# A change to a kernel

A Trainium2 kernel in Tile. Each change is traced through the code before it is run; then its result is given, and at the end why.

## The inputs

From the reference program:

~~~python
kernel_name = 'mk_gps_d1_gnn_r8_d37a01'
~~~

The reference program's inputs, by name, type and shape:

~~~text
x: float32 [6250, 256]
src: int32 [100000]
dst: int32 [100000]
L0_gnn_W_w: float32 [256, 256]
L0_gnn_W_b: float32 [256]
L0_gnn_a_w: float32 [512]
L0_gnn_a_b: float32 [1]
L0_mix_Wq: float32 [256, 256]
L0_mix_Wkv: float32 [512, 256]
L0_mix_Wproj: float32 [256, 256]
L0_mix_bproj: float32 [256]
L0_ffn_router_w: float32 [8, 256]
L0_ffn_w1: float32 [8, 256, 256]
L0_ffn_b1: float32 [8, 256]
L0_ffn_w2: float32 [8, 256, 256]
L0_ffn_b2: float32 [8, 256]
~~~

## The kernel

This version passes the check below. Parts that the changes do not touch are left out, as marked.

~~~python
import struct
from contextlib import ExitStack
import concourse.bass as bass
import concourse.tile as tile
from concourse import mybir
from concourse.masks import make_identity
from concourse._compat import with_exitstack
F32 = mybir.dt.float32
F16 = mybir.dt.float16
BF16 = mybir.dt.bfloat16
I32 = mybir.dt.int32
I16 = mybir.dt.int16
# ... lines 13 to 15 left out
AX = mybir.AxisListType
PSUM = bass.MemoryType.PSUM
DRAM = bass.MemoryType.DRAM
P = 128
N = 6250
D = 256
E = 100000
H = 8
NX = 8
NT = (N + P - 1) // P
NP = NT * P
CH = 17
CAP = CH * P
SLOTS = P * 1024
KB = 0x3C000000
PADSRC = 7000
RW = 516
RF = RW // 2
GR = 4
TILE_GROUPS = [list(range(g, min(g + GR, NT))) for g in range(0, NT, GR)]
def bits_to_float(b):
    return struct.unpack("<f", struct.pack("<I", b))[0]
def rows_of(t):
    return min(P, N - t * P)
@with_exitstack
def gps_kernel(ctx: ExitStack, tc: tile.TileContext, x, src, dst, W_w, W_b, a_w, a_b,
               Wq, Wkv, Wproj, bproj, router_w, w1, b1, w2, b2, out):
    nc = tc.nc
    V, S, G, T, SP = nc.vector, nc.scalar, nc.gpsimd, nc.tensor, nc.sync
    cpool = ctx.enter_context(tc.tile_pool(name="const", bufs=1))
    dpool = ctx.enter_context(tc.tile_pool(name="dram", bufs=1, space=DRAM))
    def const(shape, dt, name):
        return cpool.tile(shape, dt, name=name, tag=name)
    table = dpool.tile([NP, RF], F32, name="table")
    keys_d = dpool.tile([SLOTS], I32, name="keys_d")
    srcs_d = dpool.tile([SLOTS], I16, name="srcs_d")
    x2p_d = [dpool.tile([len(g) * P, D], F32, name=f"x2p_d{i}") for i, g in enumerate(TILE_GROUPS)]
    ident = const([P, P], F32, "ident")
    make_identity(nc, ident)
    ident16 = const([P, P], F16, "ident16")
    V.tensor_copy(ident16, ident)
    ones = const([P, P], F32, "ones")
    V.memset(ones, 1.0)
    ones16 = const([P, P], F16, "ones16")
    V.memset(ones16, 1.0)
    mhalf = const([P, GR], F32, "mhalf")
    V.memset(mhalf, -0.5)
    iota_sc = const([P, P, CH], F16, "iota_sc")
    G.iota(iota_sc, pattern=[[1, P], [0, CH]], base=0, channel_multiplier=0,
           allow_small_or_imprecise_dtypes=True)
    nid = const([P, NT], F32, "nid")
    G.iota(nid, pattern=[[P, NT]], base=0, channel_multiplier=1,
           allow_small_or_imprecise_dtypes=True)
    frd = const([P, NT, 2], F32, "frd")
    frm = const([P, NT, 4], BF16, "frm")
    st_i = const([1, NT + 1], I32, "st_i")
    shift = const([P, 1], F32, "shift")
    w1h = const([P, 2, NX, D], F16, "w1h")
    w1l = const([P, 2, NX, D], F16, "w1l")
    w2h = const([P, 2, NX, D], F16, "w2h")
    w2l = const([P, 2, NX, D], F16, "w2l")
    rwh = const([P, 2, NX], F16, "rwh")
    rwl = const([P, 2, NX], F16, "rwl")
    b1t = const([P, 2, NX], F32, "b1t")
    b2s = const([3 * NX, D], F16, "b2s")
    def split(hi, lo, v):
        S.copy(hi, v)
        V.tensor_tensor(lo, v, hi, op=ALU.subtract)
    with ExitStack() as pro:
        wp = pro.enter_context(tc.tile_pool(name="pro", bufs=1))
        rp = pro.enter_context(tc.tile_pool(name="prot", bufs=2))
        srt_ps = pro.enter_context(tc.tile_pool(name="srtp", bufs=1, space=PSUM))
        pps = pro.enter_context(tc.tile_pool(name="pps", bufs=1, space=PSUM))
        sI = wp.tile([125, 800], I32, name="sI")
        SP.dma_start(out=sI, in_=src.rearrange("(p c) -> p c", p=125))
        dI = wp.tile([125, 800], I32, name="dI")
        S.dma_start(out=dI, in_=dst.rearrange("(p c) -> p c", p=125))
        K0 = wp.tile([P, 1024], F32, name="K0")
        G.memset(K0, bits_to_float(KB | (PADSRC << 13)))
        V.tensor_scalar(sI, sI, 13, KB, op0=ALU.logical_shift_left, op1=ALU.bitwise_or)
        V.tensor_tensor(K0[:125, :800].bitcast(I32), sI, dI, op=ALU.bitwise_or)
        def load_T(dst_h, dst_l, w, rows):
            for r in range(0, rows, P):
                wt = rp.tile([P, D], F32, name="wt", tag="xn")
                SP.dma_start(out=wt, in_=w[r:r + P, :])
                for kc in range(2):
                    p = pps.tile([P, 512], F32, name="p_wt", tag="xt")
                    T.transpose(p[:, :P], wt[:, kc * P:(kc + 1) * P], ident)
                    if dst_l is None:
                        S.copy(dst_h[:, kc, r:r + P], p[:, :P])
                    else:
                        split(dst_h[:, kc, r:r + P], dst_l[:, kc, r:r + P], p[:, :P])
# ... lines 108 to 111 left out
        SP.dma_start(out=we[:, :, :D], in_=W_w.rearrange("(k p) o -> p k o", p=P))
        acol = wp.tile([P, 4], F32, name="acol")
        with nc.allow_non_contiguous_dma(reason="a_w by column"):
            SP.dma_start(out=acol, in_=a_w.rearrange("(j p) -> p j", p=P))
        wwt = wp.tile([P, 2, D], F32, name="wwt")
        load_T_tmp = wwt
        for r in range(2):
            for kc in range(2):
                p = pps.tile([P, 512], F32, name="p_wt", tag="xt")
                T.transpose(p[:, :P], we[:, r, kc * P:(kc + 1) * P], ident)
                S.copy(load_T_tmp[:, kc, r * P:(r + 1) * P], p[:, :P])
        for r in range(2):
            p = pps.tile([P, 512], F32, name="p_wt", tag="xt")
            for kc in range(2):
                T.matmul(p[:, :2], wwt[:, kc, r * P:(r + 1) * P], acol[:, kc::2],
                         start=(kc == 0), stop=(kc == 1))
            S.copy(we[:, r, D:], p[:, :2])
        split(weh, wel, we)
        be = wp.tile([1, NW], F32, name="be")
        SP.dma_start(out=be[:, :D], in_=W_b[None, :])
        bcol = wp.tile([P, 2], F32, name="bcol")
        ab = wp.tile([1, 1], F32, name="ab")
        with nc.allow_non_contiguous_dma(reason="bias by column"):
            SP.dma_start(out=bcol, in_=W_b.rearrange("(k p) -> p k", p=P))
            SP.dma_start(out=ab, in_=a_b[None, :])
        p = pps.tile([P, 512], F32, name="p_wt", tag="xt")
        for kc in range(2):
            T.matmul(p[0:1, :2], bcol[:, kc:kc + 1], acol[:, kc::2], start=(kc == 0), stop=(kc == 1))
        S.copy(be[:, D:], p[0:1, :2])
        V.tensor_tensor(be[:, D + 1:], be[:, D + 1:], ab, op=ALU.add)
        def bias_rows(b, w, name):
# ... lines 143 to 145 left out
            SP.dma_start(out=two[0:1, :], in_=hl[:, 0, :])
            SP.dma_start(out=two[1:2, :], in_=hl[:, 1, :])
# ... lines 148 to 158 left out
        SP.dma_start(out=bp, in_=bproj[None, :])
        bp2 = bias_rows(bp, D, "bp2")
        xT = wp.tile([P, 4, NP], F16, name="xT")
        def load_x(g):
            xt = rp.tile([P, GR, D], F32, name="xt", tag="big")
            full = [t for t in g if rows_of(t) == P]
            if full:
                n = len(full)
                SP.dma_start(out=xt[:, :n, :],
                             in_=x[full[0] * P:(full[0] + n) * P, :].rearrange("(n p) d -> p n d", p=P))
            for i, t in enumerate(g):
                r = rows_of(t)
                if r < P:
                    G.memset(xt[:, i, :], 0.0)
                    SP.dma_start(out=xt[:r, i, :], in_=x[t * P:t * P + r, :])
            return xt
        def mm3(ps, lh, w_h, w_l, last):
            k = 0
            for kc in range(2):
                for a, b in ((lh[kc], w_h), (lh[2 + kc], w_h), (lh[kc], w_l)):
                    T.matmul(ps, a, b[:, kc, :], start=(k == 0), stop=(k == 5 and last))
                    k += 1
        def elu_exp(ps):
            neg_ = rp.tile([P, D], F32, name="eneg")
            S.activation(neg_, ps, AF.Relu, scale=-1.0)
            e_ = rp.tile([P, D], F32, name="eexp")
            S.activation(e_, neg_, AF.Exp, scale=-1.0)
            return e_
        ctx_ps = pps.tile([P, 512], F32, name="ctx_ps", tag="ctx")
        def project(g):
            xt = load_x(g)
            n = len(g)
            st = rp.tile([P, GR, 6], F32, name="bst")
            mv = rp.tile([P, GR, 2], F32, name="bmv")
            rstd = rp.tile([P, GR], F32, name="rstd")
            nmr = rp.tile([P, GR], F32, name="nmr")
            for i in range(n):
                V.bn_stats(st[:, i, :], xt[:, i, :])
                V.bn_aggr(mv[:, i, :], st[:, i, :])
            G.tensor_scalar(rstd[:, :n], mv[:, :n, 1], 1e-5, None, op0=ALU.add)
            G.tensor_tensor(rstd[:, :n], rstd[:, :n], mhalf[:, :n], op=ALU.pow)
            G.tensor_tensor(nmr[:, :n], mv[:, :n, 0], rstd[:, :n], op=ALU.mult)
            G.tensor_scalar(nmr[:, :n], nmr[:, :n], -1.0, None, op0=ALU.mult)
            rt32 = rp.tile([P, GR, RF], F32, name="rt32")
            rt = rt32.bitcast(F16)
            G.memset(rt[:, :, D:D + 2], 1.0)
            for i, t in enumerate(g):
                c0 = t * P
                r = rows_of(t)
                xn = rp.tile([P, D], F32, name="xn", tag="xn")
                S.activation(xn, xt[:, i, :], AF.Identity, scale=rstd[:, i:i + 1], bias=nmr[:, i:i + 1])
                cat = rp.tile([P, 2, D], F16, name="cat", tag="cat")
                S.activation(cat[:, 0, :], xt[:, i, :], AF.Identity, scale=rstd[:, i:i + 1], bias=nmr[:, i:i + 1])
                G.tensor_tensor(cat[:, 1, :], xn, cat[:, 0, :], op=ALU.subtract)
                SP.dma_start(out=xT[:, :, c0:c0 + P], in_=cat.rearrange("p a d -> p (a d)"), transpose=True)
                lh = [xT[:, j, c0:c0 + P] for j in range(4)]
                pw = pps.tile([P, 512], F32, name="p_wh", tag="wh")
                mm3(pw[:, :NW], lh, weh, wel, False)
                T.matmul(pw[:, :NW], ones16[0:2, :], be2, start=False, stop=True)
                w32 = rp.tile([P, NW], F32, name="w32")
                S.copy(w32, pw[:, :NW])
                S.copy(rt[:, i, :D], pw[:, :D])
                G.tensor_tensor(rt[:, i, D + 4:RW], w32[:, :D], rt[:, i, :D], op=ALU.subtract)
                G.tensor_copy(frd[:, t, :], w32[:, D:])
                G.tensor_copy(rt32[:, i, P + 1:P + 2], w32[:, D:D + 1])
# ... lines 224 to 227 left out
                V.scalar_tensor_tensor(k1, pk[:, :D], 0.0, ek, op0=ALU.max, op1=ALU.add)
                v1 = rp.tile([P, D], F32, name="v1", tag="v1")
                S.copy(v1, pk[:, D:])
                for hh in range(2):
                    cs = slice(hh * P, (hh + 1) * P)
                    T.matmul(ctx_ps[:, cs], v1[:r, cs], k1[:r, cs], start=(t == 0 and hh == 0), stop=False)
                T.matmul(ctx_ps[:, 2 * P:2 * P + D], ones[:r, :], k1[:r, :], start=False, stop=(t == NT - 1))
            SP.dma_start(out=table[g[0] * P:(g[0] + n) * P, :].rearrange("(n p) w -> p n w", p=P),
                         in_=rt32[:, :n, :])
        for g in TILE_GROUPS:
            project(g)
        for dh, dl, w in ((w1h, w1l, w1), (w2h, w2l, w2)):
            for e in range(0, NX, 2):
                ws = rp.tile([P, 2, 2, D], F32, name="ws", tag="big")
                for kc in range(2):
                    SP.dma_start(out=ws[:, kc, :, :], in_=w[e:e + 2, kc * P:(kc + 1) * P, :].rearrange("e p f -> p e f"))
                G.tensor_copy(dh[:, :, e:e + 2, :], ws)
                G.tensor_tensor(dl[:, :, e:e + 2, :], ws, dh[:, :, e:e + 2, :], op=ALU.subtract)
        rws = wp.tile([NX, D], F32, name="rws")
        SP.dma_start(out=rws, in_=router_w)
        for kc in range(2):
            p = pps.tile([P, 512], F32, name="p_wt", tag="xt")
            T.transpose(p[:, :NX], rws[:, kc * P:(kc + 1) * P], ident[:NX, :NX])
            split(rwh[:, kc, :], rwl[:, kc, :], p[:, :NX])
        with nc.allow_non_contiguous_dma(reason="b1 by column"):
            for kc in range(2):
                SP.dma_start(out=b1t[:, kc, :], in_=b1[:, kc * P:(kc + 1) * P].rearrange("e p -> p e"))
        b2f = wp.tile([3 * NX, D], F32, name="b2f")
        for j in range(3):
            SP.dma_start(out=b2f[j * NX:(j + 1) * NX, :], in_=b2)
        b2h = wp.tile([3 * NX, D], F16, name="b2h")
        S.copy(b2h, b2f)
        b2l = wp.tile([3 * NX, D], F16, name="b2l")
        V.tensor_tensor(b2l, b2f, b2h, op=ALU.subtract)
        SP.dma_start(out=b2s[0:2 * NX, :], in_=b2h[0:2 * NX, :])
        SP.dma_start(out=b2s[2 * NX:, :], in_=b2l[2 * NX:, :])
        ksum = wp.tile([P, D], F32, name="ksum")
        S.copy(ksum, ctx_ps[:, 2 * P:])
        rks = wp.tile([P, D], F32, name="rks")
        V.tensor_scalar(rks, ksum, 1e-30, None, op0=ALU.max)
        V.reciprocal(rks, rks)
        ctxT = wp.tile([P, 2, P], F32, name="ctxT")
        G.memset(ctxT, 0.0)
        for hh in range(2):
            for j in range(4):
                b = slice(j * 32, (j + 1) * 32)
                c = slice(hh * P + j * 32, hh * P + (j + 1) * 32)
                V.tensor_tensor(ctxT[b, hh, b], ctx_ps[b, c], rks[b, c], op=ALU.mult)
        mph = wp.tile([P, 2, D], F16, name="mph")
        mpl = wp.tile([P, 2, D], F16, name="mpl")
        for hh in range(2):
            p = pps.tile([P, 512], F32, name="p_wt", tag="xt")
            T.matmul(p[:, :D], ctxT[:, hh, :], wpt[:, hh, :], start=True, stop=True)
            split(mph[:, hh, :], mpl[:, hh, :], p[:, :D])
        def mix(gi, g):
            n = len(g)
            xt = load_x(g)
            x2 = rp.tile([P, GR, D], F32, name="x2s")
            den = rp.tile([P, GR, H], F32, name="den")
            qks = []
            for i, t in enumerate(g):
# ... lines 289 to 293 left out
                V.scalar_tensor_tensor(q1, pq[:, :D], 0.0, eq, op0=ALU.max, op1=ALU.add)
                qk = rp.tile([P, D], F32, name="qk", bufs=GR)
                G.tensor_tensor(qk, q1, ksum, op=ALU.mult)
                V.tensor_reduce(den[:, i, :], qk.rearrange("p (h d) -> p h d", h=H), axis=AX.X, op=ALU.add)
                qks.append(qk)
            V.tensor_scalar(den[:, :n, :], den[:, :n, :], 1e-6, None, op0=ALU.max)
            V.reciprocal(den[:, :n, :], den[:, :n, :])
            for i, t in enumerate(g):
                q2 = rp.tile([P, D], F32, name="q2", tag="k1")
                G.tensor_tensor(q2.rearrange("p (h d) -> p h d", h=H), qks[i].rearrange("p (h d) -> p h d", h=H),
                                den[:, i, :].unsqueeze(2).to_broadcast([P, H, D // H]), op=ALU.mult)
                cat = rp.tile([P, 2, D], F16, name="cat", tag="cat")
                S.copy(cat[:, 0, :], q2)
                G.tensor_tensor(cat[:, 1, :], q2, cat[:, 0, :], op=ALU.subtract)
                qT = rp.tile([P, 4, P], F16, name="qT")
                SP.dma_start(out=qT, in_=cat.rearrange("p a d -> p (a d)"), transpose=True)
                po = pps.tile([P, 512], F32, name="p_o", tag="wh")
                mm3(po[:, :D], [qT[:, j, :] for j in range(4)], mph, mpl, False)
                T.matmul(po[:, :D], ones16[0:2, :], bp2, start=False, stop=True)
                V.tensor_tensor(x2[:, i, :], po[:, :D], xt[:, i, :], op=ALU.add)
            SP.dma_start(out=x2p_d[gi].rearrange("(n p) d -> p n d", p=P), in_=x2[:, :n, :])
        for gi, g in enumerate(TILE_GROUPS):
            mix(gi, g)
        with tc.high_priority():
            sgi = wp.tile([P, 8], I32, name="sgi")
            sg = wp.tile([P, 10], F32, name="sg")
            ip = wp.tile([P, 1], I32, name="ip")
            G.iota(ip, pattern=[[0, 1]], base=0, channel_multiplier=1)
            for c in range(7):
                V.tensor_scalar(sgi[:, c:c + 1], ip, c, 3, op0=ALU.logical_shift_right, op1=ALU.bitwise_and)
            V.tensor_scalar(sgi[:, 7:8], ip, 1, None, op0=ALU.bitwise_and)
            V.tensor_copy(sg[:, 0:8], sgi)
            V.tensor_scalar(sg[:, 0:7], sg[:, 0:7], -1.5, None, op0=ALU.add)
            V.tensor_tensor(sg[:, 0:7], sg[:, 0:7], sg[:, 0:7], op=ALU.mult)
            V.tensor_scalar(sg[:, 0:7], sg[:, 0:7], 1.0, None, op0=ALU.is_gt)
            V.tensor_scalar(sg[:, 0:7], sg[:, 0:7], 2.0, -1.0, op0=ALU.mult, op1=ALU.add)
            V.tensor_scalar(sg[:, 8:9], sg[:, 7:8], -2.0, 1.0, op0=ALU.mult, op1=ALU.add)
            V.tensor_scalar(sg[:, 9:10], sg[:, 7:8], 2.0, -1.0, op0=ALU.mult, op1=ALU.add)
            def neg(v, s=-1.0):
                V.tensor_scalar(v, v, s, None, op0=ALU.mult)
            def stage(d, s_, w, in_psum):
                sv = s_.rearrange("p (g two s) -> p g two s", two=2, s=w)
                dv = d.rearrange("p (g two s) -> p g two s", two=2, s=w)
                hi = sv[:, :, 1, :]
                if in_psum:
                    up = rp.tile([P, 512], F32, name="srtu")
                    uv = up.rearrange("p (g s) -> p g s", s=w)
                    S.copy(uv, hi)
                    hi = uv
                V.tensor_tensor(dv[:, :, 0, :], sv[:, :, 0, :], hi, op=ALU.min)
                V.tensor_tensor(dv[:, :, 1, :], sv[:, :, 0, :], hi, op=ALU.max)
            def swap_layout(s_):
                ps = srt_ps.tile([P, 1024], F32, name="srtp", tag="srtp")
                for j in range(8):
                    T.transpose(ps[:, j * P:(j + 1) * P], s_[:, j * P:(j + 1) * P], ident)
                return ps
            cur = rp.tile([P, 1024], F32, name="srt")
            V.tensor_copy(cur, K0)
            for k in range(1, 18):
                b = 1 << (k - 1)
                ps = False
                if k == 1:
                    neg(cur.rearrange("p (g two s) -> p g two s", two=2, s=2)[:, :, 1, :])
                elif k <= 9:
                    neg(cur.rearrange("p (g s) -> p g s", s=4 * b)[:, :, b:3 * b])
                elif k == 10:
                    neg(cur[:, :512], sg[:, 8:9])
                    neg(cur[:, 512:], sg[:, 9:10])
                else:
                    neg(cur, sg[:, k - 11:k - 10])
                if k >= 11:
                    w = 1 << (k - 11)
                    cur = swap_layout(cur)
                    ps = True
                    while w >= 1:
                        d = rp.tile([P, 1024], F32, name="srt")
                        stage(d, cur, w, ps)
                        cur, ps = d, False
                        w //= 2
                    cur = swap_layout(cur)
                    ps = True
                w = 1 << (min(k, 10) - 1)
                while w >= 1:
                    d = rp.tile([P, 1024], F32, name="srt")
                    stage(d, cur, w, ps)
                    cur, ps = d, False
                    w //= 2
            SP.dma_start(out=keys_d.rearrange("(p c) -> p c", p=P), in_=cur.bitcast(I32))
            s32 = wp.tile([P, 1024], I32, name="s32")
            V.tensor_scalar(s32, cur.bitcast(I32), 13, 0x1FFF, op0=ALU.logical_shift_right, op1=ALU.bitwise_and)
            s16 = wp.tile([P, 1024], I16, name="s16")
            V.tensor_copy(s16, s32)
            SP.dma_start(out=srcs_d.rearrange("(p c) -> p c", p=P), in_=s16)
        cnt = wp.tile([P, NT + 1], F32, name="cnt")
        negb = wp.tile([P, NT + 1], F32, name="negb")
        for t in range(NT + 1):
            G.memset(negb[:, t:t + 1], -bits_to_float(KB | (t * P << 13)) if t == 0 else
                     -bits_to_float((KB | (t * P << 13)) - 1))
        for t in range(1, NT + 1):
            sgn = rp.tile([P, 800], BF16, name="sgn")
            S.activation(sgn[:125], K0[:125, :800], AF.Sign, bias=negb[:125, t:t + 1], scale=1.0,
                         accum_out=cnt[:125, t:t + 1])
        V.memset(cnt[:, 0:1], 800.0)
        cps = pps.tile([P, 512], F32, name="cps", tag="xt")
        T.matmul(cps[0:1, :NT + 1], ones[:125, 0:1], cnt[:125, :], start=True, stop=True)
        V.tensor_scalar(st_i, cps[0:1, :NT + 1], -0.5, 0.5 * E, op0=ALU.mult, op1=ALU.add)
        V.tensor_copy(frm[:, :, 0], frd[:, :, 1])
        fra = wp.tile([P, NT], F32, name="fra")
        V.tensor_tensor(fra, frd[:, :, 1], frm[:, :, 0], op=ALU.subtract)
        V.tensor_copy(frm[:, :, 1], fra)
        V.tensor_tensor(fra, fra, frm[:, :, 1], op=ALU.subtract)
        V.tensor_copy(frm[:, :, 2], fra)
        mn = wp.tile([P, 1], F32, name="mn")
        V.tensor_reduce(mn, frd[:, :, 0], axis=AX.X, op=ALU.min)
        p = pps.tile([P, 512], F32, name="p_wt", tag="xt")
        T.transpose(p[0:1, :P], mn, ident)
        mn1 = wp.tile([1, 1], F32, name="mn1")
        V.tensor_reduce(mn1, p[0:1, :P], axis=AX.X, op=ALU.min)
        V.tensor_scalar(mn1, mn1, -1.0, 1.0, op0=ALU.mult, op1=ALU.add)
        p = pps.tile([P, 512], F32, name="p_wt", tag="xt")
        T.matmul(p[:, 0:1], ones[0:1, :], mn1, start=True, stop=True)
        V.tensor_copy(shift, p[:, 0:1])
# ... lines 416 to 629 stand in the diff
def kernel(**inputs):
    import numpy as _np
    import concourse.bacc as _bacc
    import concourse.tile as _tile
    from concourse import mybir as _mybir
    from concourse.bass_utils import run_bass_kernel_spmd as _run
    nc = _bacc.Bacc("TRN2", target_bir_lowering=False, num_devices=1)
    arrays, args = {}, []
    for name in _INS:
        a = _np.ascontiguousarray(inputs[name])
        arrays[f"in_{name}_dram"] = a
        args.append(nc.dram_tensor(f"in_{name}_dram", a.shape, _mybir.dt.from_np(a.dtype), kind="ExternalInput").ap())
    for i, (shape, dtype) in enumerate(_OUTS):
        dt = _mybir.dt.from_np(_np.dtype(dtype))
        args.append(nc.dram_tensor(f"out_{i}_dram", shape, dt, kind="ExternalOutput").ap())
    with _tile.TileContext(nc) as tc:
        gps_kernel(tc, *args)
    r = _run(nc, [arrays], core_ids=[0])
    got = tuple(r.results[0][f"out_{i}_dram"] for i in range(len(_OUTS)))
    return got[0]
~~~

## The check

Each version is built for the chip and then run in the instruction-level simulator with its race detector on. The run must end, and the outputs must be finite and agree with the reference within bounds. A version can fail by a data race, a semaphore race, a deadlock, NaN or inf, wrong values, a read of memory that it has not written, or a refusal by the build. The simulator fills memory that was never written with NaN and refuses most reads of bytes that still belong to an earlier tile. Tile gives a tile its slot at its first write; tiles of one tag take their slots in the order in which the code first writes them, while other ready work may be reordered; a deadlock over slots is found when the kernel is built.

## Change 1, to the kernel above

~~~diff
--- before.py
+++ after.py
@@ -416,214 +416,409 @@
     gp = ctx.enter_context(tc.tile_pool(name="gp", bufs=3))
     mp = ctx.enter_context(tc.tile_pool(name="mp", bufs=2))
     ps1 = ctx.enter_context(tc.tile_pool(name="ps1", bufs=1, space=PSUM))
+    nid_e = const([P, NX], F32, "nid_e")
+    G.iota(nid_e, pattern=[[1, NX]], base=0, channel_multiplier=0, allow_small_or_imprecise_dtypes=True)
+    def row(v):
+        return v.unsqueeze(1).to_broadcast([P, P, CH])
+    A = {}
+    M = {}
+    def keys(t):
+        a = A[t] = {}
+        reg = SP.value_load(st_i[0:1, t:t + 1], min_val=0, max_val=E)
+        key = mp.tile([P, CH], I32, name="key", bufs=3)
+        SP.dma_start(out=key, in_=keys_d[bass.ds(reg, CAP)].rearrange("(p c) -> p c", p=P))
+        a["srow"] = mp.tile([P, CAP], I16, name="srow", bufs=2)
+        SP.dma_start(out=a["srow"], in_=srcs_d[bass.ds(reg, CAP)].partition_broadcast(P))
+        a["x2"] = mp.tile([P, D], F32, name="x2", bufs=4)
+        SP.dma_start(out=a["x2"], in_=x2p_d[t // GR][(t % GR) * P:(t % GR + 1) * P, :])
+        a["key"] = key
+    def index(t):
+        a = A[t]
+        a["di"] = mp.tile([P, CH], I32, name="di", bufs=3)
+        V.tensor_scalar(a["di"], a["key"], 0x1FFF, None, op0=ALU.bitwise_and)
+        si = mp.tile([P, CH], I32, name="si", bufs=2)
+        V.tensor_scalar(si, a["key"], 13, 0x1FFF, op0=ALU.logical_shift_right, op1=ALU.bitwise_and)
+        a["sl"] = mp.tile([P, CH], F16, name="sl", bufs=4)
+        V.tensor_scalar(a["sl"], si, float(-t * P), None, op0=ALU.add)
     def gather(t):
-        reg = SP.value_load(st_i[0:1, t:t + 1], min_val=0, max_val=E)
-        key = mp.tile([P, CH], I32, name="key", bufs=4)
-        SP.dma_start(out=key, in_=keys_d[bass.ds(reg, CAP)].rearrange("(p c) -> p c", p=P))
-        srow = mp.tile([P, CAP], I16, name="srow", bufs=2)
-        SP.dma_start(out=srow, in_=srcs_d[bass.ds(reg, CAP)].partition_broadcast(P))
-        di = mp.tile([P, CH], I32, name="di", bufs=4)
-        V.tensor_scalar(di, key, 0x1FFF, None, op0=ALU.bitwise_and)
-        si = mp.tile([P, CH], I32, name="si", bufs=4)
-        V.tensor_scalar(si, key, 13, 0x1FFF, op0=ALU.logical_shift_right, op1=ALU.bitwise_and)
-        sl = mp.tile([P, CH], F16, name="sl", bufs=4)
-        V.tensor_scalar(sl, si, float(-t * P), None, op0=ALU.add)
-        gt = gp.tile([P, CH, RF], F32, name="gt")
+        a = A[t]
+        a["g32"] = gp.tile([P, CH, RF], F32, name="gt")
+        a["gt"] = a["g32"].bitcast(F16)
+        a["fd"] = a["g32"][:, :, P + 1]
         for c in range(CH):
-            G.indirect_dma_start(out=gt[:, c, :], out_offset=None, in_=table[:, :],
-                                 in_offset=bass.IndirectOffsetOnAxis(ap=di[:, c:c + 1], axis=0))
-        return dict(srow=srow, sl=sl, gt=gt)
-    def attend(t, g):
-        g32, sl = g["gt"], g["sl"]
-        gt = g32.bitcast(F16)
-        row = lambda v: v.unsqueeze(1).to_broadcast([P, P, CH])
-        fd = g32[:, :, P + 1]
-        oh = mp.tile([P, P, CH], F16, name="oh")
-        V.tensor_tensor(oh, iota_sc, row(sl), op=ALU.is_equal)
-        st = mp.tile([P, CAP], BF16, name="st")
-        V.tensor_scalar(st, g["srow"], nid[:, t:t + 1], None, op0=ALU.is_equal)
+            G.indirect_dma_start(out=a["g32"][:, c, :], out_offset=None, in_=table[:, :],
+                                 in_offset=bass.IndirectOffsetOnAxis(ap=a["di"][:, c:c + 1], axis=0))
+    def one_hot(t):
+        a = A[t]
+        a["oh"] = mp.tile([P, P, CH], F16, name="oh")
+        V.tensor_tensor(a["oh"], iota_sc, row(a["sl"]), op=ALU.is_equal)
+        tick()
+        a["st"] = mp.tile([P, CAP], BF16, name="st")
+        V.tensor_scalar(a["st"], a["srow"], nid[:, t:t + 1], None, op0=ALU.is_equal)
+        tick()
+    def seg_max(t):
+        a = A[t]
         fp = mp.tile([P, CH], F16, name="fp")
-        V.tensor_scalar(fp, fd, shift, None, op0=ALU.add)
+        V.tensor_scalar(fp, a["fd"], shift, None, op0=ALU.add)
+        tick()
         mm = mp.tile([P, P, CH], F16, name="mm", bufs=1)
-        V.tensor_tensor(mm, oh, row(fp), op=ALU.mult)
+        V.tensor_tensor(mm, a["oh"], row(fp), op=ALU.mult)
+        tick()
         t8 = mp.tile([P, P, 8], F16, name="t8", bufs=1)
         V.tensor_tensor(t8, mm[:, :, 0:8], mm[:, :, 8:16], op=ALU.max)
+        tick()
         V.tensor_tensor(t8[:, :, 0:4], t8[:, :, 0:4], t8[:, :, 4:8], op=ALU.max)
+        tick()
         V.tensor_tensor(t8[:, :, 0:2], t8[:, :, 0:2], t8[:, :, 2:4], op=ALU.max)
-        tm = mp.tile([P, P], F16, name="tm")
+        tick()
+        tm = a["tm"] = mp.tile([P, P], F16, name="tm")
         V.tensor_tensor(tm.unsqueeze(2), t8[:, :, 0:1], t8[:, :, 1:2], op=ALU.max)
+        tick()
         V.tensor_tensor(tm.unsqueeze(2), tm.unsqueeze(2), mm[:, :, 16:17], op=ALU.max)
-        pm = ps1.tile([P, P], F16, name="pm", tag="sm")
-        T.transpose(pm, tm, ident16)
-        mx = mp.tile([P, 2], F32, name="mx")
-        V.tensor_reduce(mx[:, 0:1], pm, axis=AX.X, op=ALU.max)
-        V.tensor_scalar(mx[:, 0:1], mx[:, 0:1], shift, frd[:, t, 1:2], op0=ALU.subtract, op1=ALU.add)
-        V.scalar_tensor_tensor(frm[:, t, 3:4], mx[:, 0:1], 0.2, mx[:, 0:1], op0=ALU.mult, op1=ALU.max)
-        pl = ps1.tile([P, CH, 4], F32, name="pl", tag="pl")
+        tick()
+    def seg_max_T(t):
+        a = A[t]
+        a["pm"] = ps1.tile([P, P], F16, name="pm", tag="sm")
+        T.transpose(a["pm"], a["tm"], ident16)
+    def seg_shift(t):
+        a = A[t]
+        mx = mp.tile([P, 1], F32, name="mx")
+        V.tensor_reduce(mx, a["pm"], axis=AX.X, op=ALU.max)
+        V.tensor_scalar(mx, mx, shift, frd[:, t, 1:2], op0=ALU.subtract, op1=ALU.add)
+        V.scalar_tensor_tensor(frm[:, t, 3:4], mx, 0.2, mx, op0=ALU.mult, op1=ALU.max)
+    def lookup(t):
+        a = A[t]
+        a["pl"] = ps1.tile([P, CH, 4], F32, name="pl", tag="pl")
         for c in range(CH):
-            T.matmul(pl[:, c, :], st[:, c:CAP:CH], frm[:, t, :], start=True, stop=True)
+            T.matmul(a["pl"][:, c, :], a["st"][:, c:CAP:CH], frm[:, t, :], start=True, stop=True)
+    def score(t):
+        a = A[t]
         z = mp.tile([P, CH], F32, name="z")
-        z3 = mp.tile([P, CH], F32, name="z3")
-        V.tensor_reduce(z, pl[:, :, 0:3], axis=AX.X, op=ALU.add)
-        V.tensor_tensor(z, z, fd, op=ALU.add)
+        V.tensor_reduce(z, a["pl"][:, :, 0:3], axis=AX.X, op=ALU.add)
+        V.tensor_tensor(z, z, a["fd"], op=ALU.add)
         V.scalar_tensor_tensor(z, z, 0.2, z, op0=ALU.mult, op1=ALU.max)
-        V.tensor_tensor(z, z, pl[:, :, 3], op=ALU.subtract)
-        S.activation(z3, z, AF.Exp)
+        V.tensor_tensor(z, z, a["pl"][:, :, 3], op=ALU.subtract)
+        a["ez"] = mp.tile([P, CH], F32, name="ez")
+        S.activation(a["ez"], z, AF.Exp)
+    def weight(t):
+        a = A[t]
         wh = mp.tile([P, CH], F16, name="wh")
-        V.tensor_copy(wh, z3)
-        wl = mp.tile([P, CH], F16, name="wl")
-        V.tensor_tensor(wl, z3, wh, op=ALU.subtract)
-        ah = mp.tile([P, P, CH], F16, name="ah")
-        V.tensor_tensor(ah, oh, row(wh), op=ALU.mult)
-        al = mp.tile([P, P, CH], F16, name="al")
-        V.tensor_tensor(al, oh, row(wl), op=ALU.mult)
-        pg = ps1.tile([P, 512], F32, name="pg", tag="pg", bufs=1)
+        V.tensor_copy(wh, a["ez"])
+        wl = mp.tile([P, CH], F32, name="wl")
+        V.tensor_tensor(wl, a["ez"], wh, op=ALU.subtract)
+        a["ah"] = mp.tile([P, P, CH], F16, name="ah", bufs=1)
+        V.tensor_tensor(a["ah"], a["oh"], row(wh), op=ALU.mult)
+        a["al"] = mp.tile([P, P, CH], F16, name="al", bufs=1)
         for c in range(CH):
-            T.matmul(pg[:, :D + 1], ah[:, :, c], gt[:, c, :D + 1], start=(c == 0), stop=False)
-            T.matmul(pg[:, :D + 1], al[:, :, c], gt[:, c, :D + 1], start=False, stop=False)
-            T.matmul(pg[:, :D], ah[:, :, c], gt[:, c, D + 4:RW], start=False, stop=(c == CH - 1))
-        rd = mp.tile([P, 1], F32, name="rd")
-        V.tensor_scalar(rd, pg[:, D:D + 1], 1e-30, None, op0=ALU.max)
-        V.reciprocal(rd, rd)
-        hp = mp.tile([P, D], F32, name="hp")
-        S.activation(hp, pg[:, :D], AF.Relu, scale=rd)
-        return hp
+            S.activation(a["al"][:, :, c], a["oh"][:, :, c], AF.Copy, scale=wl[:, c:c + 1])
+    def aggregate(t):
+        a = A[t]
+        gt = a["gt"]
+        pg = a["pg"] = ps1.tile([P, 512], F32, name="pg", tag="pg")
+        for c in range(CH):
+            T.matmul(pg[:, :D + 1], a["ah"][:, :, c], gt[:, c, :D + 1], start=(c == 0), stop=False)
+            T.matmul(pg[:, :D], a["ah"][:, :, c], gt[:, c, D + 4:RW], start=False, stop=False)
+        for c in range(CH):
+            T.matmul(pg[:, :D + 1], a["al"][:, :, c], gt[:, c, :D + 1], start=False, stop=(c == CH - 1))
     def rsqrt(v):
         w = v.shape[-1]
         yi = mp.tile([P, w], I32, name="rq_i")
         V.tensor_scalar(yi, v.bitcast(I32), 1, None, op0=ALU.logical_shift_right)
+        yield
         V.tensor_scalar(yi, yi, -1.0, float(0x5F3759DF), op0=ALU.mult, op1=ALU.add)
+        yield
         y = mp.tile([P, w], F32, name="rq_y")
         q = mp.tile([P, w], F32, name="rq_q")
         cur = yi.bitcast(F32)
         for it in range(3):
             V.tensor_tensor(q, cur, cur, op=ALU.mult)
+            yield
             V.tensor_tensor(q, q, v, op=ALU.mult)
+            yield
             V.tensor_scalar(q, q, -0.5, 1.5, op0=ALU.mult, op1=ALU.add)
+            yield
             V.tensor_tensor(v if it == 2 else y, cur, q, op=ALU.mult)
+            yield
             cur = y
-    def moe_in(gi, g, hps):
-        n = len(g)
-        x2 = mp.tile([P, GR, D], F32, name="x2")
-        SP.dma_start(out=x2[:, :n, :], in_=x2p_d[gi].rearrange("(n p) d -> p n d", p=P))
-        bst = mp.tile([P, GR, 6], F32, name="bst2")
-        mv = mp.tile([P, GR, 2], F32, name="mv2")
-        rs = mp.tile([P, GR], F32, name="rs2")
-        nm = mp.tile([P, GR], F32, name="nm2")
-        r1 = mp.tile([P, GR], F32, name="r12")
-        acc = mp.tile([P, GR, D], F32, name="acc")
-        tT = mp.tile([P, 4, GR * P], F16, name="tT")
-        th, tl = tT[:, 0:2, :], tT[:, 2:4, :]
-        lg = mp.tile([P, GR, NX], F32, name="lg")
-        for i in range(n):
-            V.tensor_tensor(x2[:, i, :], x2[:, i, :], hps[i], op=ALU.add)
-            V.bn_stats(bst[:, i, :], x2[:, i, :])
-            V.bn_aggr(mv[:, i, :], bst[:, i, :])
-            V.tensor_scalar(rs[:, i:i + 1], mv[:, i, 1:2], 1e-5, None, op0=ALU.add)
-            rsqrt(rs[:, i:i + 1])
-            V.scalar_tensor_tensor(nm[:, i:i + 1], mv[:, i, 0:1], -1.0, rs[:, i:i + 1], op0=ALU.mult, op1=ALU.mult)
-            tt = mp.tile([P, D], F32, name="tt")
-            V.tensor_scalar(tt, x2[:, i, :], rs[:, i:i + 1], nm[:, i:i + 1], op0=ALU.mult, op1=ALU.add)
-            V.tensor_scalar(r1[:, i:i + 1], rs[:, i:i + 1], 1.0, None, op0=ALU.add)
-            V.tensor_scalar(acc[:, i, :], x2[:, i, :], r1[:, i:i + 1], nm[:, i:i + 1], op0=ALU.mult, op1=ALU.add)
-            cat = mp.tile([P, 2, D], F16, name="cat2")
-            S.activation(cat[:, 0, :], x2[:, i, :], AF.Identity, scale=rs[:, i:i + 1], bias=nm[:, i:i + 1])
-            V.tensor_tensor(cat[:, 1, :], tt, cat[:, 0, :], op=ALU.subtract)
-            SP.dma_start(out=tT[:, :, i * P:(i + 1) * P], in_=cat.rearrange("p a d -> p (a d)"), transpose=True)
-            pr = ps1.tile([P, NX], F32, name="pr", tag="sm")
-            k = 0
-            for kc in range(2):
-                for a, b in ((th, rwh), (tl, rwh), (th, rwl), (tl, rwl)):
-                    T.matmul(pr, a[:, kc, i * P:(i + 1) * P], b[:, kc, :], start=(k == 0), stop=(k == 7))
-                    k += 1
-            V.tensor_copy(lg[:, i, :], pr)
+    def head(t):
+        a = A[t]
+        rd = mp.tile([P, 1], F32, name="rd")
+        V.tensor_scalar(rd, a["pg"][:, D:D + 1], 1e-30, None, op0=ALU.max)
+        V.reciprocal(rd, rd)
+        a["hp"] = mp.tile([P, D], F32, name="hp")
+        S.activation(a["hp"], a["pg"][:, :D], AF.Relu, scale=rd)
+    def norm(t):
+        a = A[t]
+        b, i = where[t]
+        if i == 0:
+            n = len(BATCH[b])
+            M[b] = dict(acc=mp.tile([P, GR, D], F32, name="acc", bufs=3), tT=mp.tile([P, 4, GR * P], F16, name="tT", bufs=3),
+                        lg=mp.tile([P, GR, NX], F32, name="lg"), n=n)
+        m = M[b]
+        x2 = a["x2"]
+        bst = mp.tile([P, 6], F32, name="bst2")
+        mv = mp.tile([P, 2], F32, name="mv2")
+        rs = mp.tile([P, 1], F32, name="rs2")
+        nm = mp.tile([P, 1], F32, name="nm2")
+        r1 = mp.tile([P, 1], F32, name="r12")
+        V.tensor_tensor(x2, x2, a["hp"], op=ALU.add)
+        yield
+        V.bn_stats(bst, x2)
+        yield
+        V.bn_aggr(mv, bst)
+        yield
+        V.tensor_scalar(rs, mv[:, 1:2], 1e-5, None, op0=ALU.add)
+        yield
+        yield from rsqrt(rs)
+        V.scalar_tensor_tensor(nm, mv[:, 0:1], -1.0, rs, op0=ALU.mult, op1=ALU.mult)
+        yield
+        V.tensor_scalar(r1, rs, 1.0, None, op0=ALU.add)
+        yield
+        tt = mp.tile([P, D], F32, name="tt")
+        V.tensor_scalar(tt, x2, rs, nm, op0=ALU.mult, op1=ALU.add)
+        yield
+        cat = mp.tile([P, 2, D], F16, name="cat2")
+        S.activation(cat[:, 0, :], x2, AF.Identity, scale=rs, bias=nm)
+        V.tensor_scalar(m["acc"][:, i, :], x2, r1, nm, op0=ALU.mult, op1=ALU.add)
+        yield
+        V.tensor_tensor(cat[:, 1, :], tt, cat[:, 0, :], op=ALU.subtract)
+        yield
+        SP.dma_start(out=m["tT"][:, :, i * P:(i + 1) * P], in_=cat.rearrange("p a d -> p (a d)"), transpose=True)
+        del A[t]
+    def route(t):
+        b, i = where[t]
+        m = M[b]
+        tT = m["tT"]
+        pr = ps1.tile([P, NX], F32, name="pr", tag="sm")
+        k = 0
+        for kc in range(2):
+            for j, w in ((kc, rwh), (2 + kc, rwh), (kc, rwl), (2 + kc, rwl)):
+                T.matmul(pr, tT[:, j, i * P:(i + 1) * P], w[:, kc, :], start=(k == 0), stop=(k == 7))
+                k += 1
+        V.tensor_copy(m["lg"][:, i, :], pr)
+    def choose(b):
+        m = M[b]
+        n, lg, acc = m["n"], m["lg"], m["acc"]
         m8 = mp.tile([P, GR, 8], F32, name="m8")
         ix = mp.tile([P, GR, 8], U32, name="ix")
         for i in range(n):
             V.max(m8[:, i, :], lg[:, i, :])
+            yield
             V.max_index(ix[:, i, :], m8[:, i, :], lg[:, i, :])
+            yield
         ixf = mp.tile([P, GR, 2], F32, name="ixf")
         V.tensor_copy(ixf[:, :n, :], ix[:, :n, 0:2])
+        yield
         pe_ = mp.tile([P, GR, 8], F32, name="pe_")
         V.tensor_tensor(pe_[:, :n, :], m8[:, :n, :], m8[:, :n, 0:1].to_broadcast([P, n, 8]), op=ALU.subtract)
+        yield
+        yield "exp"
         S.activation(pe_[:, :n, :], pe_[:, :n, :], AF.Exp)
+        yield
         zs = mp.tile([P, GR, 2], F32, name="zs")
         V.tensor_reduce(zs[:, :n, 0], pe_[:, :n, :], axis=AX.X, op=ALU.add)
+        yield
         V.reciprocal(zs[:, :n, 0], zs[:, :n, 0])
+        yield
         pp = mp.tile([P, GR, 2], F32, name="pp")
         V.tensor_tensor(pp[:, :n, :], pe_[:, :n, 0:2], zs[:, :n, 0:1].to_broadcast([P, n, 2]), op=ALU.mult)
+        yield
         V.tensor_tensor(zs[:, :n, 1], pp[:, :n, 0], pp[:, :n, 1], op=ALU.add)
+        yield
         V.tensor_scalar(zs[:, :n, 1], zs[:, :n, 1], 1e-12, None, op0=ALU.max)
+        yield
         V.reciprocal(zs[:, :n, 1], zs[:, :n, 1])
+        yield
         V.tensor_tensor(pp[:, :n, :], pp[:, :n, :], zs[:, :n, 1:2].to_broadcast([P, n, 2]), op=ALU.mult)
-        cw = mp.tile([P, GR, NX], F32, name="cw")
+        yield
+        cw = m["cw"] = mp.tile([P, GR, NX], F32, name="cw")
         c2 = mp.tile([P, GR, NX], F32, name="c2")
         c3 = mp.tile([P, GR, 3, NX], F16, name="c3")
         for i in range(n):
             V.tensor_scalar(cw[:, i, :], nid_e, ixf[:, i, 0:1], pp[:, i, 0:1], op0=ALU.is_equal, op1=ALU.mult)
+            yield
             V.tensor_scalar(c2[:, i, :], nid_e, ixf[:, i, 1:2], pp[:, i, 1:2], op0=ALU.is_equal, op1=ALU.mult)
+            yield
         V.tensor_tensor(cw[:, :n, :], cw[:, :n, :], c2[:, :n, :], op=ALU.add)
+        yield
         V.tensor_copy(c3[:, :n, 0, :], cw[:, :n, :])
+        yield
         V.tensor_tensor(c3[:, :n, 1, :], cw[:, :n, :], c3[:, :n, 0, :], op=ALU.subtract)
+        yield
         V.tensor_copy(c3[:, :n, 2, :], c3[:, :n, 0, :])
-        for i in range(n):
+        yield
+        m["c3"] = c3
+    def bias2(b):
+        m = M[b]
+        for i in range(m["n"]):
             pc = ps1.tile([3 * NX, P], F16, name="pc", tag="sm")
-            T.transpose(pc, c3[:, i, :, :].rearrange("p a b -> p (a b)"), ident16)
+            T.transpose(pc, m["c3"][:, i, :, :].rearrange("p a b -> p (a b)"), ident16)
             cT = mp.tile([3 * NX, P], F16, name="cT")
             S.copy(cT, pc)
             pb = ps1.tile([P, D], F32, name="pb", tag="pt")
             T.matmul(pb, cT, b2s, start=True, stop=True)
-            V.tensor_tensor(acc[:, i, :], acc[:, i, :], pb, op=ALU.add)
-        return dict(acc=acc, th=th, tl=tl, cw=cw)
-    def moe(gi, g, m):
-        n = len(g)
-        w = n * P
-        acc, th, tl, cw = m["acc"], m["th"], m["tl"], m["cw"]
-        for e in range(NX):
-            hh_, hl_ = [], []
-            for f in range(2):
-                ph = ps1.tile([P, 512], F32, name="ph", tag="ph", bufs=2)
+            V.tensor_tensor(m["acc"][:, i, :], m["acc"][:, i, :], pb, op=ALU.add)
+    def ffn1(u):
+        u["hs"] = []
+        w = u["w"]
+        for f in range(2):
+            ph = ps1.tile([P, 512], F32, name="ph", tag="ph", bufs=2)
+            for b, e, o in u["parts"]:
+                tT = M[b]["tT"]
+                n = M[b]["n"] * P
                 k = 0
                 for kc in range(2):
-                    for a, b in ((w1h, th), (w1h, tl), (w1l, th)):
-                        T.matmul(ph[:, :w], a[:, kc, e, f * P:(f + 1) * P], b[:, kc, :w], start=(k == 0), stop=(k == 5))
+                    for wt_, j in ((w1h, kc), (w1h, 2 + kc), (w1l, kc)):
+                        T.matmul(ph[:, o:o + n], wt_[:, kc, e, f * P:(f + 1) * P], tT[:, j, :n],
+                                 start=(k == 0), stop=(k == 5))
                         k += 1
-                h32 = mp.tile([P, GR * P], F32, name="h32")
-                S.activation(h32[:, :w], ph[:, :w], AF.Gelu, bias=b1t[:, f, e:e + 1])
-                h16 = mp.tile([P, GR * P], F16, name="h16", bufs=4)
-                S.copy(h16[:, :w], h32[:, :w])
-                l16 = mp.tile([P, GR * P], F16, name="l16", bufs=4)
-                V.tensor_tensor(l16[:, :w], h32[:, :w], h16[:, :w], op=ALU.subtract)
-                hh_.append(h16)
-                hl_.append(l16)
-            for i in range(n):
-                c = slice(i * P, (i + 1) * P)
-                py = ps1.tile([P, D], F32, name="py", tag="py", bufs=2)
-                k = 0
-                for f in range(2):
-                    for a, b in ((hh_[f], w2h), (hl_[f], w2h), (hh_[f], w2l)):
-                        T.matmul(py, a[:, c], b[:, f, e, :], start=(k == 0), stop=(k == 5))
-                        k += 1
-                V.scalar_tensor_tensor(acc[:, i, :], py, cw[:, i, e:e + 1], acc[:, i, :], op0=ALU.mult, op1=ALU.add)
-        for i, t in enumerate(g):
-            r = rows_of(t)
-            SP.dma_start(out=out[t * P:t * P + r, :], in_=acc[:r, i, :])
-    nid_e = const([P, NX], F32, "nid_e")
-    G.iota(nid_e, pattern=[[1, NX]], base=0, channel_multiplier=0, allow_small_or_imprecise_dtypes=True)
-    LEAD = 2
-    pend = {t: gather(t) for t in range(LEAD)}
-    prev = None
-    for gi, g in enumerate(TILE_GROUPS):
-        hps = []
-        for t in g:
-            if t + LEAD < NT:
-                pend[t + LEAD] = gather(t + LEAD)
-            hps.append(attend(t, pend.pop(t)))
-        m = moe_in(gi, g, hps)
-        if prev is not None:
-            moe(*prev)
-        prev = (gi, g, m)
-    moe(*prev)
+            h32 = mp.tile([P, GR * P], F32, name="h32")
+            for b, e, o in u["parts"]:
+                n = M[b]["n"] * P
+                S.activation(h32[:, o:o + n], ph[:, o:o + n], AF.Gelu, bias=b1t[:, f, e:e + 1])
+            h16 = mp.tile([P, GR * P], F16, name="h16", bufs=4)
+            S.copy(h16[:, :w], h32[:, :w])
+            u["hs"].append((h32, h16))
+    def split_h(u):
+        w = u["w"]
+        u["ls"] = []
+        for h32, h16 in u["hs"]:
+            l16 = mp.tile([P, GR * P], F16, name="l16", bufs=4)
+            V.tensor_tensor(l16[:, :w], h32[:, :w], h16[:, :w], op=ALU.subtract)
+            tick()
+            u["ls"].append(l16)
+    def ffn2(u, lo, hi):
+        hs, ls = u["hs"], u["ls"]
+        for b, e, i, o in u["rows"][lo:hi]:
+            m = M[b]
+            c = slice(o, o + P)
+            py = ps1.tile([P, D], F32, name="py", tag="py", bufs=2)
+            k = 0
+            for f in range(2):
+                for h_, w in ((hs[f][1], w2h), (ls[f], w2h), (hs[f][1], w2l)):
+                    T.matmul(py, h_[:, c], w[:, f, e, :], start=(k == 0), stop=(k == 5))
+                    k += 1
+            acc = m["acc"]
+            V.scalar_tensor_tensor(acc[:, i, :], py, m["cw"][:, i, e:e + 1], acc[:, i, :], op0=ALU.mult, op1=ALU.add)
+            tick()
+            if e == NX - 1:
+                t = BATCH[b][i]
+                r = rows_of(t)
+                SP.dma_start(out=out[t * P:t * P + r, :], in_=acc[:r, i, :])
+    def take():
+        if not units:
+            return None
+        u = dict(parts=[], rows=[], w=0)
+        while units and u["w"] + M[units[0][0]]["n"] * P <= GR * P:
+            b, e = units.pop(0)
+            n = M[b]["n"]
+            u["parts"].append((b, e, u["w"]))
+            u["rows"] += [(b, e, i, u["w"] + i * P) for i in range(n)]
+            u["w"] += n * P
+        return u
+    sizes = [1, 2] + [4] * 11 + [1, 1]
+    BATCH = []
+    where = {}
+    for n in sizes:
+        t0 = sum(len(q) for q in BATCH)
+        BATCH.append(list(range(t0, t0 + n)))
+        for i in range(n):
+            where[t0 + i] = (len(BATCH) - 1, i)
+    assert sum(sizes) == NT
+    units = []
+    pend = None
+    chosen = None
+    chains = []
+    held = []
+    def tick(k=2):
+        for _ in range(k):
+            for c in list(chains):
+                r = next(c, "end")
+                if r == "end":
+                    chains.remove(c)
+                elif r == "exp":
+                    chains.remove(c)
+                    held.append(c)
+    def flush():
+        while chains:
+            tick()
+    def release():
+        chains.extend(held)
+        held.clear()
+    def ok(t):
+        return 0 <= t < NT
+    with tc.manual_schedule():
+        keys(0)
+        keys(1)
+        index(0)
+        index(1)
+        gather(0)
+        one_hot(0)
+        s_ = 0
+        while True:
+            s_ += 1
+            t = s_ - 1
+            h = t - 1
+            if t >= NT and h >= NT and not units and pend is None and chosen is None:
+                break
+            if ok(s_ + 1):
+                keys(s_ + 1)
+            if ok(s_):
+                gather(s_)
+            b_new, chosen = chosen, None
+            ua = take()
+            if b_new is not None:
+                units += [(b_new, e) for e in range(NX)]
+            ub = take()
+            up = pend
+            if ok(h):
+                head(h)
+                chains.append(norm(h))
+            if b_new is not None:
+                chains.append(choose(b_new))
+            if ua:
+                ffn1(ua)
+            if ok(t):
+                seg_max(t)
+                seg_max_T(t)
+            if ua:
+                split_h(ua)
+            if ok(t):
+                seg_shift(t)
+            if up:
+                ffn2(up, 0, 2)
+            if ok(t):
+                lookup(t)
+                score(t)
+            if b_new is not None:
+                while not held:
+                    tick(1)
+                release()
+                tick(1)
+            if up:
+                ffn2(up, 2, GR)
+            if ok(s_ + 1):
+                index(s_ + 1)
+            if ok(s_):
+                one_hot(s_)
+            if ok(t):
+                weight(t)
+            if ub:
+                ffn1(ub)
+                split_h(ub)
+            if ua:
+                ffn2(ua, 0, GR)
+            flush()
+            if b_new is not None:
+                bias2(b_new)
+            if ok(h):
+                route(h)
+                b, i = where[h]
+                if i == len(BATCH[b]) - 1:
+                    chosen = b
+            if ok(t):
+                aggregate(t)
+            pend = ub
 _INS = ["x", "src", "dst", "L0_gnn_W_w", "L0_gnn_W_b", "L0_gnn_a_w", "L0_gnn_a_b", "L0_mix_Wq", "L0_mix_Wkv",
         "L0_mix_Wproj", "L0_mix_bproj", "L0_ffn_router_w", "L0_ffn_w1", "L0_ffn_b1", "L0_ffn_w2", "L0_ffn_b2"]
 _OUTS = [((N, D), "float32")]
~~~

### Trace

1. The diff by hunk.
 - `gather` splits into `keys`, `index` and `gather`. Tags: key 3, srow 2, x2 4 (now [P,D]), di 3, si 2, sl 4, gt 3.
 - `attend` splits into `one_hot`, `seg_max`, `seg_max_T`, `seg_shift`, `lookup`, `score`, `weight`, `aggregate` and `head`. `ah` and `al` have one slot each, `wl` becomes F32, and `al` is made by 17 ScalarE copies.
 - `moe_in` becomes the generators `norm` and `choose`, plus `route` and `bias2`. acc and tT take 3 slots; lg, cw, c2 and c3 keep the pool default.
 - `moe` becomes `ffn1`, `split_h`, `ffn2` and `take`, over units (batch, expert) packed to 512 columns.
 - The driver runs 49 tiles in batches `[1, 2] + [4] * 11 + [1, 1]`, inside `tc.manual_schedule()`.

2. Attention tags. In trip s the code runs `keys(s_ + 1)`, `gather(s_)`, the attention of t = s-1 and the norm of h = s-2.
 - Is srow with 2 slots enough? In trip 5 `keys(6)` needs the slot of srow(4), read by `one_hot(4)` in trip 4. That read comes earlier.
 - x2(6) needs the slot of x2(2). `norm(2)` ran in trip 4 and `flush()` ended it there. Tiles 3, 4, 5 and 6 fill the four slots.
 - gt(5) needs the slot of gt(2), last read by `aggregate(2)` in trip 3.
 - oh(5) needs the slot of oh(3), last read by `weight(3)` in trip 4. st(5) needs that of st(3), read by `lookup(3)` in the same trip.

3. First trips. `keys(0)`, `keys(1)`, `index(0)`, `index(1)`, `gather(0)` and `one_hot(0)` precede trip 1, which does `keys(2)`, `gather(1)` from di(1), and `seg_max(0)` on oh(0). Each name in `A[t]` is set before it is read. `head(0)` runs in trip 2 on the pg of trip 1's `aggregate(0)`.

4. PSUM. The tags are sm, pl, pg and pt with one bank each, and ph and py with two: 8 banks.
 - Can pm be overwritten in sm before `seg_shift` reads it? Between `seg_max_T(t)` and `seg_shift(t)` stands only `split_h(ua)`, plus ticks that run `norm` and `choose`; neither makes an sm tile. pc and pr come after `flush()`.
 - Packed parts in ph: each part's six matmuls finish before the next part's `start=(k == 0)`. The Trainium skill's PSUM page says that a first matmul clears bits and leaves data, so finished columns survive.
 - In pg, the low-part loop runs after the high-part loop. Its columns 0..256 have their bits set by the earlier matmuls, only c == 0 has start, and so it adds.

5. New operands. `S.activation(a["al"][:, :, c], a["oh"][:, :, c], AF.Copy, scale=wl[:, c:c + 1])` has an F16 SBUF input and output and an F32 per-partition scale. The Trainium skill's ScalarE page allows a [128,1] pointer scale. The F32 `wl` is written by VectorE from F32 `ez` and F16 `wh`. Nothing illegal shows here.

6. Hidden-layer tags. ffn1(ua) takes two h32 slots, and `split_h(ua)` reads them before `ffn1(ub)` wants them. h16 and l16 have 4 slots: up holds two and ua two. `ffn2(up, 2, GR)` ends up's use before `ffn1(ub)` takes those slots.

7. Batch timetable at the start. Batch 0 (tile 0) is chosen in trip 2 and is `b_new` in trip 3. Its eight 128-column units pack as ub in trip 3 and ua in trip 4. Batch 1 is `b_new` in trip 5, with two units per take: ub 5, ua and ub 6, ua 7. Batch 2 (tiles 3..6) is `b_new` in trip 9: e0 in 9, e1 and e2 in 10, e3 and e4 in 11, e5 and e6 in 12, e7 as ua in 13.

8. Middle trip. In trip 13 batch 3 becomes `b_new` and batch 4's first `norm` takes an acc slot. Batches 2, 3 and 4 hold the three acc and three tT slots, and batch 1 ended in trip 7. `choose(3)` takes cw beside cw(2), which ends in trip 13 with `ffn2(ua)`; cw(1) is free. Two cw slots suffice while batches arrive four trips apart.

9. Does that hold at the end, where batches 13 and 14 have one tile each?
 - Batch 12 is tiles 43..46. h = 46 falls in trip 48, so batch 12 is `b_new` in trip 49.
 - Tile 47 is h in trip 49, so batch 13 is `b_new` in trip 50. Tile 48 is h in trip 50, so batch 14 is `b_new` in trip 51.
 - Units: batch 11 was `b_new` in trip 45 and its e7 is ua in trip 49. Batch 12, at 512 columns per unit, then gives ub(49)=e0, ua(50)=e1, ub(50)=e2, ua(51)=e3, ub(51)=e4, ua(52)=e5, ub(52)=e6, ua(53)=e7.

10. The acc and tT slots in those trips: batch 14's first norm in trip 50 needs batch 11's slot. Batch 11's last read is `ffn2(ua)` in trip 49, so this closes; batches 12, 13 and 14 hold three.

11. The cw slots in the same trips. The line is `cw = m["cw"] = mp.tile([P, GR, NX], F32, name="cw")`, with no bufs, in a pool of `bufs=2`.
 - cw(12) is written in trip 49. cw(13) is written in trip 50 in the slot of cw(11), which ended in trip 49.
 - cw(14) is first written in trip 51, by `choose(14)`'s `V.tensor_scalar(cw[:, i, :], nid_e, ...)`, at latest in that trip's `flush()`.
 - Both slots are then taken. cw(12) is still to be read by `V.scalar_tensor_tensor(acc[:, i, :], py, m["cw"][:, i, e:e + 1], ...)` for e4 to e7, in `ffn2` calls of trips 52 and 53. cw(13)'s units are queued behind them.
 - The write thus waits for a release by instructions that come later on the same VectorE queue. In written order neither can go.

12. Could reordering close this? The e4..e7 reads of cw(12) do not depend on cw(14), so a free scheduler could put them first. The driver stands under `with tc.manual_schedule():`, whose name and hand-interleaved ticks indicate that written order is kept. Its body is not printed, and the Trainium skill does not say. In written order the cycle is fixed, whatever the timing.

13. Remaining places. m8, ix, pp, zs, c2 and c3 are read only within the trip of their `choose` and `bias2`, so two slots hold. lg(14) is first written by `route(48)` in trip 50, after `choose(13)`; lg(12) was last read by `choose(12)` in trip 49. The `while not held` loop ends, since `choose` always reaches `yield "exp"`. Space: gt 52,632 bytes, weights 32,768, oh, st and srow 26,112, acc and tT 24,576; with the other tiles the total still lies below 208 KiB.

14. Weighing. Ordering, banks and values show no fault. The one that stands is the third cw tile in trip 51 against two slots held by batches 12 and 13. It does not depend on data, and a slot wait that can never be met is found when the kernel is built. The forecast is a deadlock; the remaining doubt is whether `manual_schedule` permits the later VectorE reads to go first.

Verdict before the run: it deadlocks (chance of passing: 22 in 100).

### Result

The version deadlocked.

~~~text
DeadlockException: Deadlock detected!
Tile py_23323 (needed by I-23324, InstMatmult from kernel.py::699) is waiting for a slot of tag 'py' (without tag= or offset=, a tile's tag is its name) of pool 'ps1' (bufs=2); all of that tag's slots are held by py_23303, py_23313.
Tile cw_23299 (needed by I-23302, InstTensorScalarPtr from kernel.py::638) is waiting for a slot of tag 'cw' (without tag= or offset=, a tile's tag is its name) of pool 'mp' (bufs=2); all of that tag's slots are held by cw_22853, cw_23129.
If the tiles on a line above must be live at the same time, raise bufs= for their tag or give some of them another tag.
  line 840, in kernel: with _tile.TileContext(nc) as tc:
~~~

## Trying a fix

Step 11 found this fault. Tile cw_23299 is cw(14), and cw_22853 and cw_23129 are cw(12) and cw(13). Tag cw of pool mp has bufs=2. The py line follows: its slots wait on VectorE reads queued behind that write. The repair tried is to supply a third cw slot.

~~~diff
--- before.py
+++ after.py
@@ -632,5 +632,5 @@
         V.tensor_tensor(pp[:, :n, :], pp[:, :n, :], zs[:, :n, 1:2].to_broadcast([P, n, 2]), op=ALU.mult)
         yield
-        cw = m["cw"] = mp.tile([P, GR, NX], F32, name="cw")
+        cw = m["cw"] = mp.tile([P, GR, NX], F32, name="cw", bufs=3)
         c2 = mp.tile([P, GR, NX], F32, name="c2")
         c3 = mp.tile([P, GR, 3, NX], F16, name="c3")
~~~

With three slots cw(14) takes the one of cw(11), whose last read is in trip 49, while batches 12 and 13 keep theirs. No later batch follows. The cost is 128 bytes of data per partition, before any padding. The other choose tiles end within their trip, and acc and tT already have three slots. The remaining risk is a fault that the build's stop hid, such as a race or wrong values; none shows in the code. Chance of passing: 88 in 100.

The patched version passed the check.

The run confirms that a third `cw` slot ends the deadlock and that the outputs agree with the reference, though the patched version was not run on a chip. It cures the fault and adds no order. It gives up no overlap and no part of the change, only SBUF for one more small tile. No other fault showed in the check.

## Why change 1 failed

The rule is that a tile needs a free slot at its first write, so a write can never go when every slot of its tag is held by a tile whose last use is kept behind that write. That the later reads were not moved ahead of this write is shown by the message, not by the printed code. The earlier kernel was safe because it ran `moe_in` of one group and then `moe` of the previous one, so at most two `cw` tiles were live.

On a chip. The build stops while the instructions are being ordered, so no program exists and nothing reaches a chip.

The trace in hindsight. Steps 9 to 11 decided it: the timetable of trips 49 to 53 and the third cw tile. Step 11 is incomplete in "for e4 to e7, in `ffn2` calls of trips 52 and 53". The write falls in the last `tick()` of `split_h(ub)`, the ninth advance of `choose(14)` after `release()` (1 + 4 + 4), so e3 of `ffn2(ua)` in trip 51 is also still to be read. That is why `py` appears in the message, which the trace did not predict. Step 12 rested on a guess that written order is kept under `tc.manual_schedule()`; the result settles that the reads were not moved ahead of the write. The patched version differs from the failing one only in `bufs=3` on `cw`, and it passed.

To carry over. When a kernel's phases are interleaved by hand, count for each tag, at each first write, the older tiles whose last use is kept behind that write; they must be fewer than its bufs. With unequal batches, look first at the trips where small batches arrive faster than the queued units of a large one drain, here the last ones.
